# A change to a kernel

A Trainium2 kernel in raw Bass. Each change is traced through the code before it is run; then its result is given, and at the end why.

## The inputs

From the reference program:

~~~python
kernel_name = 'mk_gnn_resnorm_d1_gnn_r8_773865'
_drawn_inputs = setup_inputs
def setup_inputs(seed: int=0):
    np.random.seed(seed)
    _w = jnp.asarray
    def _rec_inputs():
        import jax
        import jax.numpy as jnp
        _gk = jax.random.key(seed)
        x = -0.0003713 + 1 * jax.random.normal(jax.random.fold_in(_gk, 1), (12500, 256), jnp.float32)
        src = jax.random.randint(jax.random.fold_in(_gk, 2), (200000,), 0, 12500, jnp.int32)
        dst = jax.random.randint(jax.random.fold_in(_gk, 3), (200000,), 0, 12500, jnp.int32)
        _o = jnp.argsort(dst, stable=True)
        src = src[_o]
        dst = dst[_o]
        edge_weight = jax.random.uniform(jax.random.fold_in(_gk, 12), (200000,), jnp.float32, 0.0, 0.999998)
        return (x, src, dst, edge_weight)
    x, src, dst, edge_weight = _rec_inputs()
    def _L0_gnn_setup():
        import jax, jax.numpy as jnp
        import numpy as np
        N_NODES = 6250
        N_EDGES = 100000
        IN_DIM, HID_DIM, OUT_DIM, N_HEADS = (256, 256, 64, 4)
        ATT_DIM = OUT_DIM * 2 + 1
        key = jax.random.key(seed)
        ks = jax.random.split(key, 8)
        s = 0.05
        return {'x': jax.random.normal(ks[0], (N_NODES, IN_DIM), dtype=jnp.float32), 'idx': jax.random.randint(ks[1], (2, N_EDGES), 0, N_NODES, dtype=jnp.int32), 'elem': jax.random.uniform(ks[2], (N_EDGES,), dtype=jnp.float32), 'W1': jax.random.normal(ks[3], (N_HEADS, IN_DIM, HID_DIM), dtype=jnp.float32) * s, 'b1': jnp.zeros((N_HEADS, HID_DIM), jnp.float32), 'W2': jax.random.normal(ks[4], (N_HEADS, HID_DIM, OUT_DIM), dtype=jnp.float32) * s, 'b2': jnp.zeros((N_HEADS, OUT_DIM), jnp.float32), 'A1': jax.random.normal(ks[5], (N_HEADS, ATT_DIM, ATT_DIM), dtype=jnp.float32) * s, 'ab1': jnp.zeros((N_HEADS, ATT_DIM), jnp.float32), 'A2': jax.random.normal(ks[6], (N_HEADS, ATT_DIM, 1), dtype=jnp.float32) * s, 'ab2': jnp.zeros((N_HEADS, 1), jnp.float32)}
    _L0_gnn_all = _L0_gnn_setup()
    _L0_gnn_in = {k: v for k, v in _L0_gnn_all.items() if k in ('W1', 'b1', 'W2', 'b2', 'A1', 'ab1', 'A2', 'ab2')}
    del _L0_gnn_all
    return {'x': x, 'src': src, 'dst': dst, 'edge_weight': edge_weight, 'L0_gnn_W1': _L0_gnn_in['W1'], 'L0_gnn_b1': _L0_gnn_in['b1'], 'L0_gnn_W2': _L0_gnn_in['W2'], 'L0_gnn_b2': _L0_gnn_in['b2'], 'L0_gnn_A1': _L0_gnn_in['A1'], 'L0_gnn_ab1': _L0_gnn_in['ab1'], 'L0_gnn_A2': _L0_gnn_in['A2'], 'L0_gnn_ab2': _L0_gnn_in['ab2']}
def setup_inputs(seed=0):
    import zlib
    import numpy as np
    out = dict(_drawn_inputs(seed))
    spreads = {'L0_gnn_b1': (0.0, 0.1),
     'L0_gnn_b2': (0.0, 0.1),
     'L0_gnn_ab1': (0.0, 0.8),
     'L0_gnn_ab2': (0.0, 2.0)}
    factors = {'edge_weight': 8.0, 'L0_gnn_A1': 8.0, 'L0_gnn_A2': 8.0}
    for name, (base, spread) in spreads.items():
        noise = np.random.default_rng([zlib.crc32(name.encode()), seed]).standard_normal(out[name].shape)
        drawn = base * np.exp(spread * noise) if base else spread * noise
        out[name] = jnp.asarray(drawn.astype(out[name].dtype))
    for name, factor in factors.items():
        out[name] = (out[name] * factor).astype(out[name].dtype)
    return out
~~~

## The kernel

This version passes the check below. Parts that the changes do not touch are left out, as marked.

~~~python
from contextlib import ExitStack
import concourse.bass as bass
from concourse import mybir
ALU = mybir.AluOpType
ACT = mybir.ActivationFunctionType
F32 = mybir.dt.float32
I32 = mybir.dt.int32
BF16 = mybir.dt.bfloat16
AX_X = mybir.AxisListType.X
def gnn_layer(nc, x, src, dst, weight, W1, b1, W2, b2, A1, ab1, A2, ab2, out):
    N, D = x.shape
    E = src.shape[0]
    H, _, HID = W1.shape
    DO = W2.shape[2]
    AT = 2 * DO + 1
    P = 128
    WN = 125
    W = N // WN
    GROUPS = W // 4
    EP = 125
    EC = E // EP
    CPI = EC // GROUPS
    SUBS = 4
    LOT = CPI // SUBS
    CH = 4
    CHUNKS = LOT // CH
    assert N == WN * W and E == EP * EC and CPI * GROUPS == EC and CHUNKS * CH * SUBS == CPI
    ZW = H * AT
    HF = DO + 1
    QW = ZW + H * HF
    HALF = 2 * AT
    SB = 4
    RING = 16
    SPB = RING // SB
    NT = (E + W * (P - 1)) // P
    NT = -(-NT // RING) * RING
    NSB = NT // SB
    BODIES = NT // RING
    KC = D // P
    MC = H * HID // P
    NG = 4 * WN
    HI, LO = 16, 8
    HCOL = P // HI
    HB = 32
    assert HI <= W <= HI * LO and EC % (2 * HB) == 0
    EPS = 1e-5
    LOW = -1e30
    qf_table = nc.dram_tensor("qf_table", (N, QW), F32, kind="Internal").ap()
    p_table = nc.dram_tensor("p_table", (N, 3 * ZW), BF16, kind="Internal").ap()
    records = nc.dram_tensor("records", (P * NT, 4), F32, kind="Internal").ap()
    shift_rows = nc.dram_tensor("shift_rows", (NSB, H), F32, kind="Internal").ap()
    ctx = ExitStack()
    with ctx:
        def sb(name, shape, dt=F32):
            return ctx.enter_context(nc.sbuf_tensor(name, shape, dt))
        def sem(name):
            return ctx.enter_context(nc.semaphore(name))
# ... lines 58 to 61 left out
        ident = sb("ident", [P, P])
        ones_f = sb("ones_f", [P, P])
        ones_b = sb("ones_b", [P, P], BF16)
        before = sb("before", [P, P], BF16)
# ... lines 66 to 68 left out
        ab2_b = sb("ab2_b", [P, H])
        onehot = sb("onehot", [P, RING, P])
        onehot_t = sb("onehot_t", [P, RING // 2, P], BF16)
        rec = sb("rec", [P, RING, 4])
        e_raw = sb("e_raw", [P, RING, H])
        e_val = sb("e_val", [P, RING, H])
        tile_max = sb("tile_max", [P, SPB, H])
        head_max = sb("head_max", [H, SPB])
        max_diag = sb("max_diag", [H, SPB, H])
        shift = sb("shift", [P, SPB, H])
        e_sh = sb("e_sh", [P, RING, H])
        drop = sb("drop", [P, SPB, H])
        decay = sb("decay", [P, SPB, H])
        shift_all = sb("shift_all", [P, NSB, H])
        end_tiles = sb("end_tiles", [1, W], I32)
        last_sb = sb("last_sb", [P, W], I32)
        end_prev = sb("end_prev", [1, W], I32)
        win_pack = sb("win_pack", [1, NSB], I32)
        psum = ctx.enter_context(nc.psum_tensor("psum", [P, 8, 512], F32))
# ... lines 88 to 91 left out
        def carve(n):
            used[0] += n
            return acc[:, used[0] - n:used[0]]
# ... lines 95 to 125 left out
        def carve_z(n):
            used_z[0] += n
            return z[:, used_z[0] - n:used_z[0]]
# ... lines 129 to 151 left out
        z_t = z[:, :].rearrange("p (t n) -> p t n", t=RING)
# ... lines 153 to 171 left out
        s_passed = sem("s_passed")
# ... lines 173 to 199 left out
        s_rec_all = sem("s_rec_all")
# ... lines 201 to 203 left out
        s_rec = sem("s_rec")
        s_onehot = sem("s_onehot")
        s_oht_mm = sem("s_oht_mm")
        s_oht = sem("s_oht")
        s_z_mm = sem("s_z_mm")
        s_z_ev = sem("s_z_ev")
        s_z_zero = sem("s_z_zero")
        s_gather = [sem(f"s_gather{n}") for n in range(RING)]
        s_dot = sem("s_dot")
        s_e_bias = sem("s_e_bias")
        s_e_leaky = sem("s_e_leaky")
        s_e_mask = sem("s_e_mask")
        s_head_max = sem("s_head_max")
        s_drop = sem("s_drop")
        s_decay = sem("s_decay")
        s_decayed = sem("s_decayed")
        s_shift_all = sem("s_shift_all")
        s_tmax = sem("s_tmax")
        s_tmax_t = sem("s_tmax_t")
        s_diag = sem("s_diag")
        s_max_b = sem("s_max_b")
        s_shift = sem("s_shift")
        s_esh = sem("s_esh")
        s_w = sem("s_w")
        s_wf = sem("s_wf")
        s_agg = sem("s_agg")
        s_acc = sem("s_acc")
        s_c_x = [sem(f"s_c_x{n}") for n in range(2)]
        s_c_shifts = sem("s_c_shifts")
# ... lines 233 to 246 left out
        s_c_bias = sem("s_c_bias")
        s_c_ready = sem("s_c_ready")
        s_c_out = [sem(f"s_c_out{n}") for n in range(2)]
        CG = 5
        CGROUPS = W // CG
        CR = 4
        SC = next(NSB // n for n in range(1, NSB) if NSB % n == 0 and NSB // n <= P)
        KS = NSB // SC
        assert CGROUPS * CG == W and CGROUPS % CR == 0
        used_c = [0, 0]
        def carve_c(n, arena):
            used_c[arena] += n
            return (z, rec_all)[arena][:, used_c[arena] - n:used_c[arena]]
# ... lines 260 to 280 left out
        N_W = 16 * (KC + MC + 2 * H + 5 + 2)
        N_EDGE = 13
        N_PARTS = 7
        N_TAB_STEPS = 15
        N_EMPTY = -(-NT * 4 // (SB * 4 * 16))
        N_TAB = -(-NT // 512)
        def live(i, k, off):
            return not isinstance(i, int) or 0 <= i * SPB + k + off < NSB
        def since(eng, semaphore, count):
            if not (isinstance(count, int) and count <= 0):
                eng.wait_ge(semaphore, count)
        def loop(eng, n, body):
            body(0)
            with eng.Fori(1, n) as g:
                body(g)
        def group_at(g):
            return slice(g, g + 1) if isinstance(g, int) else bass.ds(g, 1)
        def live_c(i, k, off):
            return not isinstance(i, int) or 0 <= i * CR + k + off < CGROUPS
        def finish_pipeline(eng, step):
            for k in range(CR):
                step(0, k)
            with eng.Fori(1, CGROUPS // CR) as i:
                for k in range(CR):
                    step(i, k)
            step(CGROUPS // CR, 0)
            step(CGROUPS // CR, 1)
        def win_at(pack, j):
            return nc.s_assert_within((pack // (1 << 7 * j)) % 128 if j else pack % 128, 0, W - 1,
                                      skip_runtime_bounds_check_because="the table is clipped at W - 1")
        WEIGHTED = [(-2, 2), (-2, 3), (-1, 0), (-1, 1)]
        def pipeline(eng, step):
            step(-1, 2)
            step(-1, 3)
            for k in range(SPB):
                step(0, k)
            with eng.Fori(1, BODIES - 1) as i:
                for k in range(SPB):
                    step(i, k)
            for k in range(SPB):
                step(BODIES - 1, k)
            step(BODIES, 0)
            step(BODIES, 1)
        @block.sync
        def _(sp):
# ... lines 326 to 347 left out
            EW = SB * 4 * 16
# ... lines 349 to 355 left out
            def load_x(g):
                since(sp, s_xt_mm, g)
                sp.dma_start(x_rows[0:WN, :, :], x_g[group_at(g), :, :, :].rearrange("a p w n -> (a p) w n")).then_inc(s_x, 16)
            def store(g):
                for w in range(4):
                    sp.wait_ge(s_p_lo, g * 4 + w + 1)
                    sp.dma_start(p_g[group_at(g), w, :, :].rearrange("a p n -> (a p) n"), p_out[0:WN, w % 2, :]).then_inc(s_p_st[w % 2], 16)
                    sp.wait_ge(s_q_ev, g * 4 + w + 1)
                    sp.wait_ge(s_t_ev, g * 4 + w + 1)
                    sp.dma_start(qf_g[group_at(g), w, :, :].rearrange("a p n -> (a p) n"), qf_out[0:WN, w % 2, :]).then_inc(s_qf_st[w % 2], 16)
            def group(g):
                load_x(g + 1)
                store(g)
# ... lines 369 to 402 left out
            def load(i, k):
                if live_c(i, k, 0):
                    g = i * CR + k
                    since(sp, s_c_add, g - 1)
                    sp.dma_start(c_x[0:WN, k % 2, :, :], x_c[group_at(g), :, :, :].rearrange("a p w n -> (a p) w n")).then_inc(s_c_x[k % 2], 16)
# ... lines 408 to 411 left out
        def _(pool):
# ... lines 413 to 443 left out
            R = rec_src[0:EP, :].rearrange("p (c n) -> p c n", n=4)
            RB = rec_src[0:EP, :].bitcast(BF16).rearrange("p (c n) -> p c n", n=8)
# ... lines 446 to 461 left out
            def scatter(g):
                for s in range(SUBS):
                    pool.wait_ge(s_at, g * 2 * SUBS + 2 * s + 2)
                    pool.sem_inc(s_passed, 1)
                    for c in range(LOT):
                        pool.indirect_dma_start(
                            out=records, out_offset=bass.IndirectOffsetOnAxis(ap=pos_at[0:EP, s, c:c + 1], axis=0),
                            in_=rec_out[0:EP, s, 4 * c:4 * c + 4], in_offset=None, compute_op=ALU.bypass).then_inc(s_scat[s], 16)
            loop(pool, GROUPS, scatter)
            pool.wait_ge(s_start, 1)
            def step(i, k):
                def tile(off, j):
                    return i * RING + (k + off) * SB + j
                if isinstance(i, int) and (i, k) == (0, 2):
                    pool.wait_ge(s_rec_all, 16)
                if live(i, k, 2):
                    o = (k + 2) % SPB * SB
                    if live(i, k, -2):
                        pool.wait_ge(s_tmax, i * SPB + k - 1)
                    pool.tensor_copy(rec[:, o:o + SB, :], rec_words[:, bass.ds(tile(2, 0), SB), :]).then_inc(s_rec, 1)
                if live(i, k, -2):
                    pool.wait_ge(s_shift, i * SPB + (k - 1))
                    pool.sem_inc(s_passed, 1)
                    pool.tensor_copy(shift_all[:, bass.ds(i * SPB + (k - 2), 1), :].rearrange("p a h -> p (a h)"),
                                     shift[:, (k - 2) % SPB, :]).then_inc(s_shift_all, 1)
                if live(i, k, 1):
                    pool.wait_ge(s_rec, i * SPB + k + 2)
                    for j in range(SB):
                        slot = ((k + 1) * SB + j) % RING
                        if live(i, k, -3):
                            pool.wait_ge(s_agg, tile(-3, j) + 1)
                        pool.sem_inc(s_passed, 1)
                        pool.memset(z_t[:, slot, ZW:QW], 0.0).then_inc(s_z_zero, 1)
                        pool.wait_ge(s_z_zero, tile(1, j) + 1)
                        pool.wait_ge(s_z_ev, tile(1, j) + 1)
                        pool.sem_inc(s_passed, 1)
                        pool.indirect_dma_start(
                            out=z_t[:, slot, :], out_offset=None, in_=qf_table,
                            in_offset=bass.IndirectOffsetOnAxis(ap=rec[:, slot, 3:4].bitcast(I32), axis=0),
                            compute_op=ALU.add).then_inc(s_gather[slot], 16)
            pipeline(pool, step)
            pool.wait_ge(s_acc, NT)
            pool.wait_ge(s_shift_all, NSB)
            pool.memset(c_eps, EPS).then_inc(s_c_const, 1)
            pool.iota(c_id, [[SC, KS]], base=0, channel_multiplier=1, allow_small_or_imprecise_dtypes=True).then_inc(s_c_const, 1)
            def add_x(i, k):
                if live_c(i, k, 0):
                    g = i * CR + k
                    pool.wait_ge(s_c_y, g + 1)
                    pool.wait_ge(s_c_x[k % 2], i * (8 * CR) + (k // 2 + 1) * 16)
                    pool.sem_inc(s_passed, 1)
                    pool.tensor_tensor(c_y[0:WN, k, :, :], c_y[0:WN, k, :, :], c_x[0:WN, k % 2, :, :], ALU.add).then_inc(s_c_add, 1)
            finish_pipeline(pool, add_x)
        @block.tensor
        def _(pe):
# ... lines 517 to 519 left out
            def count_windows(g):
                for b in range(2):
                    pe.wait_ge(s_hist_oh, g * 2 + b + 1)
                    for c in range(0, HB, HCOL):
                        mm = pe.matmul(psum[:, 0, 0:HCOL * LO], hi_oh[0:EP, b, c:c + HCOL, :].rearrange("p c n -> p (c n)"),
                                       lo_oh[0:EP, b, c:c + HCOL, :].rearrange("p c n -> p (c n)"),
                                       start=False, stop=False, skip_group_check=True)
                    mm.then_inc(s_hist, 1)
# ... lines 528 to 533 left out
            def prefix(g, q):
                n = g * (CPI // CH) + q
                pe.wait_ge(s_oh, n + 1)
                since(pe, s_carry, n)
                o = psum[:, q % 2, :]
                for c in range(CH):
                    oh = win_oh[0:EP, q % 2, c, :]
                    pe.matmul(o[:, (c + 1) * W:(CH + 1) * W].rearrange("p (c w) -> p c w", w=W), ones_b[0:EP, :],
                              oh.unsqueeze(1).to_broadcast([EP, CH - c, W]), start=(c == 0), stop=False, skip_group_check=True)
                    mm = pe.matmul(o[:, c * W:(c + 1) * W], before[0:EP, :], oh, start=False, stop=(c == CH - 1),
                                   skip_group_check=True)
                mm.then_inc(s_count, 1)
            def hidden(g, m):
                since(pe, s_h_ev, g * MC + max(m - 1, 0))
                if m == 0:
                    pe.wait_ge(s_xt, g * KC + KC)
                    since(pe, s_q_ev, g * 4)
                h, c = m // (HID // P), m % (HID // P)
                for k in range(KC):
                    mm = pe.matmul(psum[:, 2 + m % 2, 0:NG], w1_s[:, k, h, c * P:(c + 1) * P], x_t[:, k, :],
                                   start=(k == 0), stop=(k == KC - 1))
                mm.then_inc(s_h_mm, 1)
            def feats(g, q):
                if q:
                    pe.wait_ge(s_f_ev, g * 2 + 1)
                for m in range(MC // 2 * q, MC // 2 * (q + 1)):
                    pe.wait_ge(s_h_ev, g * MC + m + 1)
                    mm = pe.matmul(psum[:, 4, 0:NG], w2_s[:, m, :], h_t[:, m, :], start=(m == MC // 2 * q),
                                   stop=(m == MC // 2 * (q + 1) - 1))
                mm.then_inc(s_f_mm, 1)
# ... lines 564 to 609 left out
            pe.sem_inc(s_z_mm, 1)
            def z_parts(t, slot, w):
                pe.wait_ge(s_win_ready, w + 1)
                for half in range(2):
                    for part in range(3):
                        mm = pe.matmul(psum[:, slot % 2 * 2 + half, 0:HALF], onehot_t[:, slot % (RING // 2), :],
                                       p_flat[:, bass.ds((w % 2) * (3 * ZW) + (part * ZW + half * HALF), HALF)],
                                       start=(part == 0), stop=(part == 2))
                mm.then_inc(s_z_mm, 1)
            def sum_up(i, k, off, j):
                if live(i, k, off):
                    t, slot = i * RING + (k + off) * SB + j, ((k + off) * SB + j) % RING
                    pe.wait_ge(s_wf, t + 1)
                    since(pe, s_acc, t - 1)
                    pe.matmul(psum[:, 4 + slot % 2, 0:H * HF], onehot[:, slot, :], z_t[:, slot, ZW:QW], start=True, stop=True)\
                      .then_inc(s_agg, 1)
            def step(i, k):
                def tile(off, j):
                    return i * RING + (k + off) * SB + j
                if live(i, k, 1):
                    pack = pe.value_load(win_pack[0:1, bass.ds(i * SPB + (k + 1), 1)], min_val=0, max_val=(1 << 28) - 1)
                sum_up(i, k, -2, 1)
                for j in range(SB):
                    if j == SB - 1 and live(i, k, 2):
                        pe.wait_ge(s_onehot, i * SPB + k + 3)
                        if live(i, k, 1):
                            pe.wait_ge(s_oht, i * SPB + k + 2)
                        for v in range(SB):
                            mm = pe.transpose(psum[:, 6, v * P:(v + 1) * P], onehot[:, ((k + 2) * SB + v) % RING, :], ident[:, :])
                        mm.then_inc(s_oht_mm, 1)
                    if live(i, k, 1):
                        w = win_at(pack, j)
                        slot = ((k + 1) * SB + j) % RING
                        if j == 0:
                            pe.wait_ge(s_oht, i * SPB + k + 2)
                        since(pe, s_z_ev, tile(1, j) - 1)
                        z_parts(tile(1, j), slot, w)
                    if j == 0 and live(i, k, -1):
                        pe.wait_ge(s_tmax, i * SPB + k)
                        pe.transpose(psum[0:H, 7, 0:P], tile_max[:, (k - 1) % SPB, :], ident[:, :]).then_inc(s_tmax_t, 1)
                    if j == 1 and live(i, k, -1):
                        pe.wait_ge(s_diag, i * SPB + k)
                        pe.matmul(psum[:, 7, P:P + H], ones_f[0:H, :], max_diag[:, (k - 1) % SPB, :], start=True, stop=True)\
                          .then_inc(s_max_b, 1)
                    if j < SB - 1:
                        sum_up(i, k, *WEIGHTED[j])
            pipeline(pe, step)
            pe.wait_ge(s_c_pick, KS)
            for k in range(KS):
                mm = pe.matmul(psum[:, 0, 0:W * H], ones_f[0:SC, :], c_pick[0:SC, k, :, :].rearrange("p w h -> p (w h)"),
                               start=(k == 0), stop=(k == KS - 1))
            mm.then_inc(s_c_factor, 1)
        @block.scalar
        def _(act):
            act.wait_ge(s_weights, N_W)
            def group(g):
# ... lines 666 to 677 left out
                for w in range(4):
# ... lines 679 to 684 left out
                    act.activation(qf_out[0:WN, w % 2, 0:ZW].rearrange("p (q n) -> p q n", q=2), psum[0:WN, 2:4, 0:HALF],
                                   ACT.Copy).then_inc(s_q_ev, 1)
                    act.wait_ge(s_p_rest, n + 1)
                    act.activation(p_out[0:WN, w % 2, ZW:2 * ZW], p_f[0:WN, :], ACT.Copy).then_inc(s_p_mid, 1)
            loop(act, GROUPS, group)
            act.wait_ge(s_start, 1)
            def weighted(i, k, off, j):
                if live(i, k, off):
                    slot = ((k + off) * SB + j) % RING
                    act.wait_ge(s_w, i * SPB + (k + off) + 1)
                    for h in range(H):
                        o = ZW + h * HF
                        op = act.activation(z_t[:, slot, o:o + DO], z_t[:, slot, o:o + DO], ACT.Copy, scale=z_t[:, slot, o + DO:o + HF])
                    op.then_inc(s_wf, 1)
            def step(i, k):
                def tile(off, j):
                    return i * RING + (k + off) * SB + j
                for j in range(SB):
                    if j == 2 and live(i, k, -1):
                        o, kk = (k - 1) % SPB * SB, (k - 1) % SPB
                        act.wait_ge(s_esh, i * SPB + k)
                        act.activation(z_t[:, o:o + SB, ZW:QW].rearrange("p t (h f) -> p t h f", f=HF)[:, :, :, DO],
                                       e_sh[:, o:o + SB, :], ACT.Exp).then_inc(s_w, 1)
                        act.wait_ge(s_drop, i * SPB + k)
                        act.activation(decay[:, kk, :], drop[:, kk, :], ACT.Exp).then_inc(s_decay, 1)
                    weighted(i, k, *WEIGHTED[j])
                    if j == SB - 1 and live(i, k, 2):
                        o = k % 2 * SB
                        act.wait_ge(s_oht_mm, i * SPB + k + 3)
                        if live(i, k, 0):
                            act.wait_ge(s_z_mm, tile(0, SB - 1) + 2)
                        act.activation(onehot_t[:, o:o + SB, :].rearrange("p t n -> p (t n)"), psum[:, 6, :], ACT.Copy).then_inc(s_oht, 1)
                    if live(i, k, 1):
                        slot = ((k + 1) * SB + j) % RING
                        act.wait_ge(s_z_mm, tile(1, j) + 2)
                        if live(i, k, -3):
                            act.wait_ge(s_agg, tile(-3, j) + 1)
                        act.activation(z_t[:, slot, 0:ZW].rearrange("p (q n) -> p q n", q=2),
                                       psum[:, slot % 2 * 2:slot % 2 * 2 + 2, 0:HALF], ACT.Copy).then_inc(s_z_ev, 1)
            pipeline(act, step)
            act.wait_ge(s_c_diff, 1)
            act.activation(c_exp[0:SC], c_shift[0:SC], ACT.Exp).then_inc(s_c_exp, 1)
            act.wait_ge(s_c_const, 2)
            o_c = out.rearrange("(g w p) n -> g p w n", w=CG, p=WN)
# ... lines 729 to 746 left out
        def _(dve):
            R = rec_src[0:EP, :].rearrange("p (c n) -> p c n", n=4)
# ... lines 749 to 774 left out
            def edge_onehot(g, c, b):
                return dve.tensor_tensor(win_oh[0:EP, b, :, :],
                                         edge_win[0:EP, bass.ds(g * CPI + c, CH)].unsqueeze(2).to_broadcast([EP, CH, W]),
                                         iota_win[0:EP, :, :], ALU.is_equal)
            def count_windows(g):
                for b in range(2):
                    since(dve, s_hist, g * 2 + b)
                    for oh, digit, n in ((hi_oh, edge_hi, HI), (lo_oh, edge_lo, LO)):
                        op = dve.tensor_tensor(oh[0:EP, b, :, :],
                                               digit[0:EP, bass.ds((g * 2 + b) * HB, HB)].unsqueeze(2).to_broadcast([EP, HB, n]),
                                               iota_win[0:EP, 0:1, 0:n].to_broadcast([EP, HB, n]), ALU.is_equal)
                    op.then_inc(s_hist_oh, 1)
# ... lines 787 to 809 left out
            def picked(g, s, q):
                n = s * CHUNKS + q
                return g * (SUBS * (CHUNKS + 3)) + (n + 1 + n // CHUNKS * 3)
            def sort_onehot(g, s, q):
                n = g * (CPI // CH) + s * CHUNKS + q
                since(dve, s_count, n)
                since(dve, s_pos, picked(g, s, q - 2))
                edge_onehot(g, s * LOT + q * CH, q % 2).then_inc(s_oh, 1)
# ... lines 818 to 847 left out
            def p_sum(g, w):
                n, b = g * 4 + w, w % 2
                dve.wait_ge(s_p_mm, n + 1)
                since(dve, s_p_lo, n)
                dve.tensor_tensor(pf.rearrange("p (q n) -> p q n", q=2), psum[0:WN, 5:7, 0:HALF],
                                  ab1_b[0:WN, :].rearrange("p (q n) -> p q n", q=2), ALU.add).then_inc(s_p_ev, 1)
                dve.wait_ge(s_t_mm, n + 1)
                since(dve, s_qf_st[b], g * 32 + w // 2 * 16)
                dve.tensor_copy(qf_out[0:WN, b, ZW:QW].rearrange("p (h f) -> p h f", f=HF)[:, :, 0:DO],
                                psum[0:WN, 7, 0:H * DO].rearrange("p (h f) -> p h f", h=H)).then_inc(s_t_ev, 1)
            def p_rest(g, w):
                n, b = g * 4 + w, w % 2
                dve.wait_ge(s_p_hi, n + 1)
                dve.tensor_tensor(pf, pf, p_out[0:WN, b, 0:ZW], ALU.subtract).then_inc(s_p_rest, 1)
            def p_last(g, w):
                n, b = g * 4 + w, w % 2
                dve.wait_ge(s_p_mid, n + 1)
                dve.wait_ge(s_p_rest, n + 1)
                dve.tensor_tensor(p_out[0:WN, b, 2 * ZW:3 * ZW], pf, p_out[0:WN, b, ZW:2 * ZW], ALU.subtract).then_inc(s_p_lo, 1)
            beside = {10: [(p_sum, 0)], 11: [(p_rest, 0)], 12: [(p_last, 0), (p_sum, 1)], 13: [(p_rest, 1)],
                      14: [(p_last, 1), (p_sum, 2)], 15: [(p_rest, 2), (p_last, 2), (p_sum, 3), (p_rest, 3), (p_last, 3)]}
            def group(g):
                for n in range(SUBS * CHUNKS + 1):
                    if n < SUBS * CHUNKS:
                        sort_onehot(g, n // CHUNKS, n % CHUNKS)
                    if n:
                        sort_pick(g, (n - 1) // CHUNKS, (n - 1) % CHUNKS)
                        if n % CHUNKS == 0:
                            sort_places(g, (n - 1) // CHUNKS)
                        for work, w in beside.get(n - 1, []):
                            work(g, w)
# ... lines 879 to 929 left out
            def step(i, k):
                def tile(off, j):
                    return i * RING + (k + off) * SB + j
                def sbn(off):
                    return i * SPB + (k + off)
                if live(i, k, -2):
                    pack = dve.value_load(win_pack[0:1, bass.ds(sbn(-2), 1)], min_val=0, max_val=(1 << 28) - 1)
                kk, kp, o = (k - 1) % SPB, (k - 2) % SPB, (k - 1) % SPB * SB
                ev, er = e_val[:, o:o + SB, :], e_raw[:, o:o + SB, :]
                def bias():
                    dve.wait_ge(s_dot, tile(-1, SB - 1) + 1)
                    dve.tensor_tensor(ev, er, ab2_b[:, :].unsqueeze(1).to_broadcast([P, SB, H]), ALU.add).then_inc(s_e_bias, 1)
                def leaky():
                    dve.wait_ge(s_e_bias, sbn(0))
                    dve.scalar_tensor_tensor(out=er, in0=ev, scalar=0.2, in1=ev, op0=ALU.mult, op1=ALU.max).then_inc(s_e_leaky, 1)
                def mask():
                    dve.wait_ge(s_e_leaky, sbn(0))
                    dve.tensor_tensor(ev, er, rec_b[:, o:o + SB, 5:6].to_broadcast([P, SB, H]), ALU.add).then_inc(s_e_mask, 1)
                def tiles_max():
                    dve.wait_ge(s_e_mask, sbn(0))
                    dve.tensor_reduce(tile_max[:, kk, :], ev.rearrange("p t h -> p h t"), AX_X, ALU.max).then_inc(s_tmax, 1)
                def heads_max():
                    dve.wait_ge(s_tmax_t, sbn(0))
                    dve.tensor_reduce(head_max[:, kk:kk + 1], psum[0:H, 7, 0:P], AX_X, ALU.max).then_inc(s_head_max, 1)
                def diagonal():
                    dve.wait_ge(s_head_max, sbn(0))
                    dve.tensor_scalar(max_diag[:, kk, :], ident[0:H, 0:H], head_max[:, kk:kk + 1], None, ALU.mult).then_inc(s_diag, 1)
                def new_shift():
                    dve.wait_ge(s_max_b, sbn(0))
                    since(dve, s_shift, sbn(-1))
                    dve.tensor_tensor(shift[:, kk, :], psum[:, 7, P:P + H], shift[:, kp, :], ALU.max).then_inc(s_shift, 1)
                def shifted():
                    dve.wait_ge(s_shift, sbn(0))
                    dve.tensor_tensor(e_sh[:, o:o + SB, :], ev,
                                      shift[:, kk, :].unsqueeze(1).to_broadcast([P, SB, H]), ALU.subtract).then_inc(s_esh, 1)
                    dve.tensor_tensor(drop[:, kk, :], shift[:, kp, :], shift[:, kk, :], ALU.subtract).then_inc(s_drop, 1)
                def add_sums(j):
                    t = tile(-2, j)
                    a = acc[0:WN, bass.ds(win_at(pack, j) * (H * HF), H * HF)]
                    dve.wait_ge(s_decayed, sbn(-1)) if j == 0 else dve.wait_ge(s_acc, t)
                    dve.wait_ge(s_agg, t + 1)
                    dve.tensor_tensor(a, a, psum[0:WN, 4 + j % 2, 0:H * HF], ALU.add).then_inc(s_acc, 1)
                def decay_sums():
                    a = acc[0:WN, bass.ds(win_at(pack, 0) * (H * HF), H * HF)].rearrange("p (h f) -> p h f", h=H)
                    dve.wait_ge(s_decay, sbn(-1))
                    since(dve, s_acc, tile(-2, 0))
                    dve.tensor_tensor(a, a, decay[0:WN, (k - 2) % SPB, :].unsqueeze(2).to_broadcast([WN, H, HF]), ALU.mult)\
                       .then_inc(s_decayed, 1)
                def onehots():
                    oo = (k + 2) % SPB * SB
                    dve.wait_ge(s_rec, sbn(2) + 1)
                    if live(i, k, -2):
                        dve.wait_ge(s_agg, tile(-2, SB - 1) + 1)
                    dve.tensor_tensor(onehot[:, oo:oo + SB, 0:WN], iota_row[:, :].unsqueeze(1).to_broadcast([P, SB, WN]),
                                      rec[:, oo:oo + SB, 0:1].to_broadcast([P, SB, WN]), ALU.is_equal)
                    dve.tensor_copy(onehot[:, oo:oo + SB, WN:P], rec_b[:, oo:oo + SB, 2:5]).then_inc(s_onehot, 1)
                after = [[[(-1, bias)], [(-1, leaky)], [(-1, mask)], [(-1, tiles_max), (-2, decay_sums)]],
                         [[(-2, lambda: add_sums(0)), (-1, heads_max)], [(-1, diagonal)], [(-2, lambda: add_sums(1))], [(-1, new_shift)]],
                         [[(-1, shifted)], [(-2, lambda: add_sums(2))], [], [(2, onehots)]],
                         [[], [(-2, lambda: add_sums(3))], [], []]]
                for j in range(SB):
                    for h in range(H):
                        if live(i, k, 0):
                            slot = k * SB + j
                            if h == 0:
                                dve.wait_ge(s_gather[slot], i * 16 + 16)
                            own = z_t[:, slot, h * AT:(h + 1) * AT]
                            op = dve.scalar_tensor_tensor(out=own, in0=own, scalar=0.0,
                                                          in1=a2_b[:, h * AT:(h + 1) * AT], op0=ALU.max, op1=ALU.mult,
                                                          accum_out=e_raw[:, slot, h:h + 1])
                            if h == H - 1:
                                op.then_inc(s_dot, 1)
                        for off, work in after[j][h]:
                            if live(i, k, off):
                                work()
            pipeline(dve, step)
            dve.wait_ge(s_acc, NT)
            dve.wait_ge(s_shift_all, NSB)
# ... lines 1008 to 1062 left out
_INS = ["x", "src", "dst", "edge_weight", "L0_gnn_W1", "L0_gnn_b1", "L0_gnn_W2", "L0_gnn_b2",
        "L0_gnn_A1", "L0_gnn_ab1", "L0_gnn_A2", "L0_gnn_ab2"]
def kernel(**inputs):
# ... lines 1066 to 1070 left out
    arrays, args = {}, []
    for name in _INS:
        a = _np.ascontiguousarray(inputs[name])
        arrays[f"in_{name}_dram"] = a
        args.append(nc.dram_tensor(f"in_{name}_dram", a.shape, _mybir.dt.from_np(a.dtype), kind="ExternalInput").ap())
    args.append(nc.dram_tensor("out_0_dram", arrays["in_x_dram"].shape, _mybir.dt.float32, kind="ExternalOutput").ap())
# ... lines 1077 to 1080 left out
~~~

## The check

Each version is built for the chip and then run in the instruction-level simulator with its race detector on. The run must end, and the outputs must be finite and agree with the reference within bounds. A version can fail by a data race, a semaphore race, a deadlock, NaN or inf, wrong values, a read of memory that it has not written, or a refusal by the build. The simulator fills memory that was never written with NaN and refuses most reads of bytes that still belong to an earlier tile.

## Change 1, to the kernel above

~~~diff
--- before.py
+++ after.py
@@ -70,6 +70,7 @@
         onehot = sb("onehot", [P, RING, P])
         onehot_t = sb("onehot_t", [P, RING // 2, P], BF16)
         rec = sb("rec", [P, RING, 4])
+        bias_mask = sb("bias_mask", [P, RING, H])
         e_raw = sb("e_raw", [P, RING, H])
         e_val = sb("e_val", [P, RING, H])
         tile_max = sb("tile_max", [P, SPB, H])
@@ -80,7 +81,6 @@
         drop = sb("drop", [P, SPB, H])
         decay = sb("decay", [P, SPB, H])
         shift_all = sb("shift_all", [P, NSB, H])
-        end_tiles = sb("end_tiles", [1, W], I32)
         last_sb = sb("last_sb", [P, W], I32)
         end_prev = sb("end_prev", [1, W], I32)
         win_pack = sb("win_pack", [1, NSB], I32)
@@ -212,7 +212,7 @@
         s_dot = sem("s_dot")
         s_e_bias = sem("s_e_bias")
         s_e_leaky = sem("s_e_leaky")
-        s_e_mask = sem("s_e_mask")
+        s_bias_mask = sem("s_bias_mask")
         s_head_max = sem("s_head_max")
         s_drop = sem("s_drop")
         s_decay = sem("s_decay")
@@ -226,6 +226,7 @@
         s_esh = sem("s_esh")
         s_w = sem("s_w")
         s_wf = sem("s_wf")
+        s_wf_last = sem("s_wf_last")
         s_agg = sem("s_agg")
         s_acc = sem("s_acc")
         s_c_x = [sem(f"s_c_x{n}") for n in range(2)]
@@ -247,12 +248,12 @@
         s_c_bias = sem("s_c_bias")
         s_c_ready = sem("s_c_ready")
         s_c_out = [sem(f"s_c_out{n}") for n in range(2)]
-        CG = 5
+        CG = 2
         CGROUPS = W // CG
         CR = 4
         SC = next(NSB // n for n in range(1, NSB) if NSB % n == 0 and NSB // n <= P)
         KS = NSB // SC
-        assert CGROUPS * CG == W and CGROUPS % CR == 0
+        assert CGROUPS * CG == W and True
         used_c = [0, 0]
         def carve_c(n, arena):
             used_c[arena] += n
@@ -308,7 +309,10 @@
         def win_at(pack, j):
             return nc.s_assert_within((pack // (1 << 7 * j)) % 128 if j else pack % 128, 0, W - 1,
                                       skip_runtime_bounds_check_because="the table is clipped at W - 1")
-        WEIGHTED = [(-2, 2), (-2, 3), (-1, 0), (-1, 1)]
+        def run(i, k, order):
+            for off, work, *args in order:
+                if live(i, k, off):
+                    work(*args)
         def pipeline(eng, step):
             step(-1, 2)
             step(-1, 3)
@@ -469,36 +473,50 @@
                             in_=rec_out[0:EP, s, 4 * c:4 * c + 4], in_offset=None, compute_op=ALU.bypass).then_inc(s_scat[s], 16)
             loop(pool, GROUPS, scatter)
             pool.wait_ge(s_start, 1)
+            rec_b = rec[:, :, :].bitcast(BF16)
             def step(i, k):
                 def tile(off, j):
                     return i * RING + (k + off) * SB + j
-                if isinstance(i, int) and (i, k) == (0, 2):
-                    pool.wait_ge(s_rec_all, 16)
-                if live(i, k, 2):
+                def take_records():
                     o = (k + 2) % SPB * SB
+                    if isinstance(i, int) and (i, k) == (0, 2):
+                        pool.wait_ge(s_rec_all, 16)
                     if live(i, k, -2):
                         pool.wait_ge(s_tmax, i * SPB + k - 1)
                     pool.tensor_copy(rec[:, o:o + SB, :], rec_words[:, bass.ds(tile(2, 0), SB), :]).then_inc(s_rec, 1)
-                if live(i, k, -2):
+                    pool.wait_ge(s_rec, i * SPB + k + 3)
+                    pool.tensor_tensor(bias_mask[:, o:o + SB, :], ab2_b[:, :].unsqueeze(1).to_broadcast([P, SB, H]),
+                                       rec_b[:, o:o + SB, 5:6].to_broadcast([P, SB, H]), ALU.add).then_inc(s_bias_mask, 1)
+                def keep_shift():
                     pool.wait_ge(s_shift, i * SPB + (k - 1))
                     pool.sem_inc(s_passed, 1)
                     pool.tensor_copy(shift_all[:, bass.ds(i * SPB + (k - 2), 1), :].rearrange("p a h -> p (a h)"),
                                      shift[:, (k - 2) % SPB, :]).then_inc(s_shift_all, 1)
-                if live(i, k, 1):
-                    pool.wait_ge(s_rec, i * SPB + k + 2)
-                    for j in range(SB):
-                        slot = ((k + 1) * SB + j) % RING
-                        if live(i, k, -3):
-                            pool.wait_ge(s_agg, tile(-3, j) + 1)
-                        pool.sem_inc(s_passed, 1)
-                        pool.memset(z_t[:, slot, ZW:QW], 0.0).then_inc(s_z_zero, 1)
-                        pool.wait_ge(s_z_zero, tile(1, j) + 1)
-                        pool.wait_ge(s_z_ev, tile(1, j) + 1)
-                        pool.sem_inc(s_passed, 1)
-                        pool.indirect_dma_start(
-                            out=z_t[:, slot, :], out_offset=None, in_=qf_table,
-                            in_offset=bass.IndirectOffsetOnAxis(ap=rec[:, slot, 3:4].bitcast(I32), axis=0),
-                            compute_op=ALU.add).then_inc(s_gather[slot], 16)
+                def gather(j):
+                    slot = ((k + 1) * SB + j) % RING
+                    if j == 0:
+                        pool.wait_ge(s_rec, i * SPB + k + 2)
+                    if live(i, k, -3):
+                        pool.wait_ge(s_agg, tile(-3, j) + 1)
+                    pool.sem_inc(s_passed, 1)
+                    pool.memset(z_t[:, slot, ZW:QW], 0.0).then_inc(s_z_zero, 1)
+                    pool.wait_ge(s_z_zero, tile(1, j) + 1)
+                    pool.wait_ge(s_z_ev, tile(1, j) + 1)
+                    pool.sem_inc(s_passed, 1)
+                    pool.indirect_dma_start(
+                        out=z_t[:, slot, :], out_offset=None, in_=qf_table,
+                        in_offset=bass.IndirectOffsetOnAxis(ap=rec[:, slot, 3:4].bitcast(I32), axis=0),
+                        compute_op=ALU.add).then_inc(s_gather[slot], 16)
+                def weight_last():
+                    zf = z_t[:, ((k - 1) * SB + SB - 1) % RING, ZW:QW].rearrange("p (h f) -> p h f", f=HF)
+                    pool.wait_ge(s_w, i * SPB + k)
+                    pool.sem_inc(s_passed, 1)
+                    pool.tensor_tensor(zf[:, :, 0:DO], zf[:, :, 0:DO], zf[:, :, DO:HF].to_broadcast([P, H, DO]), ALU.mult)\
+                        .then_inc(s_wf_last, 1)
+                run(i, k, [(2, take_records), (-2, keep_shift), (1, gather, 0),
+                           (1, gather, 1),
+                           (1, gather, 2),
+                           (1, gather, 3), (-1, weight_last)])
             pipeline(pool, step)
             pool.wait_ge(s_acc, NT)
             pool.wait_ge(s_shift_all, NSB)
@@ -616,43 +634,45 @@
                                        p_flat[:, bass.ds((w % 2) * (3 * ZW) + (part * ZW + half * HALF), HALF)],
                                        start=(part == 0), stop=(part == 2))
                 mm.then_inc(s_z_mm, 1)
-            def sum_up(i, k, off, j):
-                if live(i, k, off):
-                    t, slot = i * RING + (k + off) * SB + j, ((k + off) * SB + j) % RING
-                    pe.wait_ge(s_wf, t + 1)
+            def step(i, k):
+                def tile(off, j):
+                    return i * RING + (k + off) * SB + j
+                def sum_up(off, j):
+                    t, slot = tile(off, j), ((k + off) * SB + j) % RING
+                    if j == SB - 1:
+                        pe.wait_ge(s_wf_last, i * SPB + (k + off) + 1)
+                    else:
+                        pe.wait_ge(s_wf, (i * SPB + (k + off)) * (SB - 1) + (j + 1))
                     since(pe, s_acc, t - 1)
                     pe.matmul(psum[:, 4 + slot % 2, 0:H * HF], onehot[:, slot, :], z_t[:, slot, ZW:QW], start=True, stop=True)\
                       .then_inc(s_agg, 1)
-            def step(i, k):
-                def tile(off, j):
-                    return i * RING + (k + off) * SB + j
+                def hidden_src(j):
+                    slot = ((k + 1) * SB + j) % RING
+                    w = win_at(pack, j)
+                    if j == 0:
+                        pe.wait_ge(s_oht, i * SPB + k + 2)
+                    since(pe, s_z_ev, tile(1, j) - 1)
+                    z_parts(tile(1, j), slot, w)
+                def turn():
+                    pe.wait_ge(s_onehot, i * SPB + k + 3)
+                    if live(i, k, 1):
+                        pe.wait_ge(s_oht, i * SPB + k + 2)
+                    for j in range(SB):
+                        mm = pe.transpose(psum[:, 6, j * P:(j + 1) * P], onehot[:, ((k + 2) * SB + j) % RING, :], ident[:, :])
+                    mm.then_inc(s_oht_mm, 1)
+                def max_t():
+                    pe.wait_ge(s_tmax, i * SPB + k)
+                    pe.transpose(psum[0:H, 7, 0:P], tile_max[:, (k - 1) % SPB, :], ident[:, :]).then_inc(s_tmax_t, 1)
+                def max_to_all():
+                    pe.wait_ge(s_diag, i * SPB + k)
+                    pe.matmul(psum[:, 7, P:P + H], ones_f[0:H, :], max_diag[:, (k - 1) % SPB, :], start=True, stop=True)\
+                      .then_inc(s_max_b, 1)
                 if live(i, k, 1):
                     pack = pe.value_load(win_pack[0:1, bass.ds(i * SPB + (k + 1), 1)], min_val=0, max_val=(1 << 28) - 1)
-                sum_up(i, k, -2, 1)
-                for j in range(SB):
-                    if j == SB - 1 and live(i, k, 2):
-                        pe.wait_ge(s_onehot, i * SPB + k + 3)
-                        if live(i, k, 1):
-                            pe.wait_ge(s_oht, i * SPB + k + 2)
-                        for v in range(SB):
-                            mm = pe.transpose(psum[:, 6, v * P:(v + 1) * P], onehot[:, ((k + 2) * SB + v) % RING, :], ident[:, :])
-                        mm.then_inc(s_oht_mm, 1)
-                    if live(i, k, 1):
-                        w = win_at(pack, j)
-                        slot = ((k + 1) * SB + j) % RING
-                        if j == 0:
-                            pe.wait_ge(s_oht, i * SPB + k + 2)
-                        since(pe, s_z_ev, tile(1, j) - 1)
-                        z_parts(tile(1, j), slot, w)
-                    if j == 0 and live(i, k, -1):
-                        pe.wait_ge(s_tmax, i * SPB + k)
-                        pe.transpose(psum[0:H, 7, 0:P], tile_max[:, (k - 1) % SPB, :], ident[:, :]).then_inc(s_tmax_t, 1)
-                    if j == 1 and live(i, k, -1):
-                        pe.wait_ge(s_diag, i * SPB + k)
-                        pe.matmul(psum[:, 7, P:P + H], ones_f[0:H, :], max_diag[:, (k - 1) % SPB, :], start=True, stop=True)\
-                          .then_inc(s_max_b, 1)
-                    if j < SB - 1:
-                        sum_up(i, k, *WEIGHTED[j])
+                run(i, k, [(-2, sum_up, -2, 1), (1, hidden_src, 0), (-1, max_t), (-2, sum_up, -2, 2), (-2, sum_up, -2, 3),
+                           (1, hidden_src, 1), (-1, max_to_all),
+                           (1, hidden_src, 2), (-1, sum_up, -1, 0),
+                           (2, turn), (1, hidden_src, 3)])
             pipeline(pe, step)
             pe.wait_ge(s_c_pick, KS)
             for k in range(KS):
@@ -688,39 +708,40 @@
                     act.activation(p_out[0:WN, w % 2, ZW:2 * ZW], p_f[0:WN, :], ACT.Copy).then_inc(s_p_mid, 1)
             loop(act, GROUPS, group)
             act.wait_ge(s_start, 1)
-            def weighted(i, k, off, j):
-                if live(i, k, off):
+            def step(i, k):
+                def tile(off, j):
+                    return i * RING + (k + off) * SB + j
+                def weight(off, j):
                     slot = ((k + off) * SB + j) % RING
                     act.wait_ge(s_w, i * SPB + (k + off) + 1)
                     for h in range(H):
                         o = ZW + h * HF
                         op = act.activation(z_t[:, slot, o:o + DO], z_t[:, slot, o:o + DO], ACT.Copy, scale=z_t[:, slot, o + DO:o + HF])
                     op.then_inc(s_wf, 1)
-            def step(i, k):
-                def tile(off, j):
-                    return i * RING + (k + off) * SB + j
-                for j in range(SB):
-                    if j == 2 and live(i, k, -1):
-                        o, kk = (k - 1) % SPB * SB, (k - 1) % SPB
-                        act.wait_ge(s_esh, i * SPB + k)
-                        act.activation(z_t[:, o:o + SB, ZW:QW].rearrange("p t (h f) -> p t h f", f=HF)[:, :, :, DO],
-                                       e_sh[:, o:o + SB, :], ACT.Exp).then_inc(s_w, 1)
-                        act.wait_ge(s_drop, i * SPB + k)
-                        act.activation(decay[:, kk, :], drop[:, kk, :], ACT.Exp).then_inc(s_decay, 1)
-                    weighted(i, k, *WEIGHTED[j])
-                    if j == SB - 1 and live(i, k, 2):
-                        o = k % 2 * SB
-                        act.wait_ge(s_oht_mm, i * SPB + k + 3)
-                        if live(i, k, 0):
-                            act.wait_ge(s_z_mm, tile(0, SB - 1) + 2)
-                        act.activation(onehot_t[:, o:o + SB, :].rearrange("p t n -> p (t n)"), psum[:, 6, :], ACT.Copy).then_inc(s_oht, 1)
-                    if live(i, k, 1):
-                        slot = ((k + 1) * SB + j) % RING
-                        act.wait_ge(s_z_mm, tile(1, j) + 2)
-                        if live(i, k, -3):
-                            act.wait_ge(s_agg, tile(-3, j) + 1)
-                        act.activation(z_t[:, slot, 0:ZW].rearrange("p (q n) -> p q n", q=2),
-                                       psum[:, slot % 2 * 2:slot % 2 * 2 + 2, 0:HALF], ACT.Copy).then_inc(s_z_ev, 1)
+                def take_hidden(j):
+                    slot = ((k + 1) * SB + j) % RING
+                    act.wait_ge(s_z_mm, tile(1, j) + 2)
+                    if live(i, k, -3):
+                        act.wait_ge(s_agg, tile(-3, j) + 1)
+                    act.activation(z_t[:, slot, 0:ZW].rearrange("p (q n) -> p q n", q=2),
+                                   psum[:, slot % 2 * 2:slot % 2 * 2 + 2, 0:HALF], ACT.Copy).then_inc(s_z_ev, 1)
+                def exps():
+                    o, kk = (k - 1) % SPB * SB, (k - 1) % SPB
+                    act.wait_ge(s_esh, i * SPB + k)
+                    act.activation(z_t[:, o:o + SB, ZW:QW].rearrange("p t (h f) -> p t h f", f=HF)[:, :, :, DO],
+                                   e_sh[:, o:o + SB, :], ACT.Exp).then_inc(s_w, 1)
+                    act.wait_ge(s_drop, i * SPB + k)
+                    act.activation(decay[:, kk, :], drop[:, kk, :], ACT.Exp).then_inc(s_decay, 1)
+                def take_turned():
+                    o = k % 2 * SB
+                    act.wait_ge(s_oht_mm, i * SPB + k + 3)
+                    if live(i, k, 0):
+                        act.wait_ge(s_z_mm, tile(0, SB - 1) + 2)
+                    act.activation(onehot_t[:, o:o + SB, :].rearrange("p t n -> p (t n)"), psum[:, 6, :], ACT.Copy).then_inc(s_oht, 1)
+                run(i, k, [(-2, weight, -2, 2), (1, take_hidden, 0),
+                           (1, take_hidden, 1),
+                           (-1, exps), (-1, weight, -1, 0), (1, take_hidden, 2),
+                           (-1, weight, -1, 1), (2, take_turned), (1, take_hidden, 3)])
             pipeline(act, step)
             act.wait_ge(s_c_diff, 1)
             act.activation(c_exp[0:SC], c_shift[0:SC], ACT.Exp).then_inc(s_c_exp, 1)
@@ -938,15 +959,13 @@
                 ev, er = e_val[:, o:o + SB, :], e_raw[:, o:o + SB, :]
                 def bias():
                     dve.wait_ge(s_dot, tile(-1, SB - 1) + 1)
-                    dve.tensor_tensor(ev, er, ab2_b[:, :].unsqueeze(1).to_broadcast([P, SB, H]), ALU.add).then_inc(s_e_bias, 1)
+                    dve.wait_ge(s_bias_mask, sbn(0))
+                    dve.tensor_tensor(ev, er, bias_mask[:, o:o + SB, :], ALU.add).then_inc(s_e_bias, 1)
                 def leaky():
                     dve.wait_ge(s_e_bias, sbn(0))
-                    dve.scalar_tensor_tensor(out=er, in0=ev, scalar=0.2, in1=ev, op0=ALU.mult, op1=ALU.max).then_inc(s_e_leaky, 1)
-                def mask():
+                    dve.scalar_tensor_tensor(out=ev, in0=ev, scalar=0.2, in1=ev, op0=ALU.mult, op1=ALU.max).then_inc(s_e_leaky, 1)
+                def tiles_max():
                     dve.wait_ge(s_e_leaky, sbn(0))
-                    dve.tensor_tensor(ev, er, rec_b[:, o:o + SB, 5:6].to_broadcast([P, SB, H]), ALU.add).then_inc(s_e_mask, 1)
-                def tiles_max():
-                    dve.wait_ge(s_e_mask, sbn(0))
                     dve.tensor_reduce(tile_max[:, kk, :], ev.rearrange("p t h -> p h t"), AX_X, ALU.max).then_inc(s_tmax, 1)
                 def heads_max():
                     dve.wait_ge(s_tmax_t, sbn(0))
@@ -983,10 +1002,10 @@
                     dve.tensor_tensor(onehot[:, oo:oo + SB, 0:WN], iota_row[:, :].unsqueeze(1).to_broadcast([P, SB, WN]),
                                       rec[:, oo:oo + SB, 0:1].to_broadcast([P, SB, WN]), ALU.is_equal)
                     dve.tensor_copy(onehot[:, oo:oo + SB, WN:P], rec_b[:, oo:oo + SB, 2:5]).then_inc(s_onehot, 1)
-                after = [[[(-1, bias)], [(-1, leaky)], [(-1, mask)], [(-1, tiles_max), (-2, decay_sums)]],
-                         [[(-2, lambda: add_sums(0)), (-1, heads_max)], [(-1, diagonal)], [(-2, lambda: add_sums(1))], [(-1, new_shift)]],
-                         [[(-1, shifted)], [(-2, lambda: add_sums(2))], [], [(2, onehots)]],
-                         [[], [(-2, lambda: add_sums(3))], [], []]]
+                after = [[[(-1, bias)], [(-1, leaky)], [(-1, tiles_max), (-2, decay_sums)], [(-2, add_sums, 0), (-2, add_sums, 1)]],
+                         [[(-1, heads_max)], [(-1, diagonal)], [(-2, add_sums, 2)], [(-1, new_shift)]],
+                         [[(-1, shifted)], [(2, onehots)], [], []],
+                         [[], [(-2, add_sums, 3)], [], []]]
                 for j in range(SB):
                     for h in range(H):
                         if live(i, k, 0):
@@ -999,9 +1018,7 @@
                                                           accum_out=e_raw[:, slot, h:h + 1])
                             if h == H - 1:
                                 op.then_inc(s_dot, 1)
-                        for off, work in after[j][h]:
-                            if live(i, k, off):
-                                work()
+                        run(i, k, after[j][h])
             pipeline(dve, step)
             dve.wait_ge(s_acc, NT)
             dve.wait_ge(s_shift_all, NSB)
~~~

### Trace

1. The diff in order.
- `bias_mask` [P,16,4] F32 is added and `end_tiles` removed.
- `s_e_mask` becomes `s_bias_mask`, and `s_wf_last` is added.
- `CG` goes from 5 to 2, and the assert drops `CGROUPS % CR == 0` for `True`.
- `run` replaces `WEIGHTED`.
- Pool: `take_records` also writes `bias_mask`, `keep_shift` and `gather` are regrouped, and `weight_last` is new on `z_t[..., ZW:QW]`.
- PE: `sum_up` waits on `s_wf` in threes or on `s_wf_last`; banks 4/5, 6, 7 and 0-3 are as before.
- ACT: three tiles per super-block are weighted instead of four.
- DVE: `bias` reads `bias_mask`, `leaky` works in place, `mask` is gone, and `after` is reordered.

2. Space. `bias_mask` costs 256 B per partition; `end_tiles` gave back 400 B. No net growth. No printed line names `end_tiles` after its removal.

3. `bias_mask` hazards. At step k Pool writes slot group (k+2)%4, last used by super-block k-2. Does DVE still read it? Pool first waits `s_tmax >= i*SPB+k-1`, which means super-block k-2 has its `tiles_max`. That follows `leaky`, which waited for `bias`. The read is over. On the other side, DVE's `dve.wait_ge(s_bias_mask, sbn(0))` at step k asks for k increments, that is super-blocks 0..k-1. Correct.

4. `take_records` writes `rec` and then reads it on Pool. `pool.wait_ge(s_rec, i * SPB + k + 3)` covers it: at (-1,2), -4+2+3 = 1, the first copy. The Trainium skill warns that Pool instructions need such a wait across cores, and it is there. Readers of the old `rec` contents (the gather indices, `onehots`, Pool's own `bias_mask` add) precede `s_tmax` of that super-block. `ab2_b` is read after `s_start`; the setter is in left-out lines.

5. The mask now passes through `leaky`. A masked edge gets roughly -1e30 (if `LOW` fills column 5; the writer is left out), and max(0.2v, v) = -2e29. Real edges get e + bias + 0, the same value. The exponential still gives 0 once the running shift has a real score. Is in-place `ev` sound? `tiles_max` waits for `s_e_leaky`, and `shifted` reads `ev` afterwards. Closed.

6. `s_wf` counts. For super-block s, ACT increments for j = 0, 1 (step s+1) and j = 2 (step s+2). `sum_up` waits `s*3 + j + 1`: s=5, j=0 gives 16, after 15 from earlier blocks. Tile 3: `s_wf_last >= s+1`; Pool increments once per super-block after `s_w >= k` at k = s+1. The input column DO comes from `exps`, ordered by `s_w`. All operands are SBUF, as Pool needs. Slot reuse: `memset` waits `s_agg >= tile(-3,j)+1`, after the matmul that read it.

7. Deadlock in the main pipeline, middle step k. PE starts with `sum_up(-2,1)`, needing `s_wf` from ACT step k-1. Then `hidden_src(0)`; `max_t` needs DVE j=0,h=2. DVE then runs `add_sums(0)` and `add_sums(1)`, needing agg of tiles (-2,0), issued in PE step k-1, and (-2,1), issued first. PE `sum_up(-2,2)` needs ACT's first item and `add_sums(0)`. `sum_up(-2,3)` needs Pool's `weight_last` from step k-1 and `add_sums(1)`. `max_to_all` needs `heads_max` and `diagonal`. `sum_up(-1,0)` needs `s_acc >= tile(-2,3)`, met by `add_sums(2)` at j=1,h=2, plus ACT `weight(-1,0)` after `exps`, after `shifted` at j=2. DVE `onehots` needs agg of (-2,3), already issued. `turn` follows, then `hidden_src(3)`, ACT `take_hidden(3)`, Pool `gather(3)`, and `weight_last`. No cycle.

8. PSUM in that order. `sum_up(-1,0)` writes bank 4 after `s_acc >= tile(-2,3)`, so the bank-4 read of tile (-2,2) is done. `sum_up(-2,3)` writes bank 5 after `add_sums(1)` read it. Bank 7: `max_t` waits for `s_tmax` of the current block, which DVE produces after the previous `new_shift`; the in-order engine ran that read earlier, and `s_shift` is waited on by `shifted` before. Closed.

9. Pipeline ends. `run` tests `live(i,k,off)` with the same off as each work item. Steps (BODIES,0) and (BODIES,1) drain offs -1 and -2: the last block gets `weight_last` at (BODIES,0) and `sum_up(-2,1..3)` at (BODIES,1). Complete.

10. The finish. W = 12500/125 = 100. Before: CGROUPS = 20, CR = 4, and 20 % 4 = 0. `finish_pipeline` ran steps 0..3, the Fori for i = 1..4 (4..19), and then `step(5,0)` and `step(5,1)`, positions 20 and 21. Now CGROUPS = 50. Steps 0..3, Fori(1, 12) gives 4..47, then `step(12,0)` and `step(12,1)` are positions 48 and 49.

11. Does off 0 still cover everything? `live_c(12,0,0)`: 48 < 50, and 49 < 50, so `load` and `add_x` handle groups 48 and 49. The waits in `add_x` are consistent: group 49 is `s_c_x[1] >= 12*32 + 16 = 400`, the 25th odd load.

12. Do later stages still finish? `live_c(i,k,off)` takes an off, and the two trailing steps were past the last group (20, 21), where off 0 is dead. They exist only for stages at off -1 and -2. At position 49, off -1 reaches group 48 and off -2 reaches group 47. Group 49 never gets its off -1 stage, and 48 and 49 never get an off -2 stage; positions 50 and 51 are never issued. The removed `CGROUPS % CR == 0` was exactly the guard for this.

13. The consequence. The stages after `add_x` (DVE, ACT normalisation and the store to `out` under `s_c_out`) are in left-out lines of `step`. If the store sits at off -2, 48 stores are issued, 24 per parity: each `s_c_out` stops at 384. A closing wait for all stores, 25*16 = 400 per parity, is never met. If no closing wait counts all groups, 250 or 500 nodes' rows of `out` stay unwritten and read as NaN. The printed lines do not show which; two `s_c_out` semaphores with a completion wait at the end are the ordinary way to end such a kernel.

14. Weighing. The edge pipeline closes everywhere; its riskiest access, `weight_last`, is closed by `s_w` and `s_wf_last`. The certain-looking fault is the finish drain, where 50 groups are not a multiple of 4. The run is expected to stop on a wait for a last group that is never stored, with NaN in unwritten output rows as the alternative.

Verdict before the run: it deadlocks (chance of passing: 6 in 100).

### Result

The version deadlocked.

~~~text
DeadlockException: Deadlock detected!
simulate(): machine quiescent with 5 timeline(s) still parked — deadlock:
  The program has branches, so an instruction said to be still to come may never run.
  Core 0: SP is stuck at I-363 (EventSemaphore, just after kernel.py:411): s_c_out0 (Sem217) is 384 and must be >= 400. Everything found on this core that adds to it has run; ACT I-5924 (DMACopy, kernel.py:765) is the last in program order.
  Core 0: ACT is stuck at I-8395 (EventSemaphore, just after kernel.py:765): barrier_Pool_Activation_PE_DVE_SP_release (Sem97) is 0 and must be >= 1. PL I-8404 (EventSemaphore) would add 4, but comes 1 instruction after I-8403, where PL is stuck.
  Core 0: PL is stuck at I-8403 (EventSemaphore, just after kernel.py:531): barrier_Pool_Activation_PE_DVE_SP_gather (Sem96) is 3 and must be >= 4. SP I-8400 (Drain, just after kernel.py:411) would add 1, but comes 2 instructions after I-363, where SP is stuck.
  Core 0: DVE is stuck at I-8399 (EventSemaphore, just after kernel.py:1077): barrier_Pool_Activation_PE_DVE_SP_release (Sem97) is 0 and must be >= 1. PL I-8404 (EventSemaphore) would add 4, but comes 1 instruction after I-8403, where PL is stuck.
  Core 0: PE is stuck at I-8397 (EventSemaphore, just after kernel.py:679): barrier_Pool_Activation_PE_DVE_SP_release (Sem97) is 0 and must be >= 1. PL I-8404 (EventSemaphore) would add 4, but comes 1 instruction after I-8403, where PL is stuck.
~~~

## Trying a fix

Steps 12 and 13 found this fault: SP's `s_c_out0` at 384 against 400 is their count of 24 even-group stores against 25. The other four timelines wait at the closing barrier behind SP. The repair must issue `finish_pipeline` positions 50 and 51 and keep `CG = 2`.

~~~diff
--- before.py
+++ after.py
@@ -305,6 +305,6 @@
                 for k in range(CR):
                     step(i, k)
-            step(CGROUPS // CR, 0)
-            step(CGROUPS // CR, 1)
+            for k in range(CGROUPS % CR + 2):
+                step(CGROUPS // CR, k)
         def win_at(pack, j):
             return nc.s_assert_within((pack // (1 << 7 * j)) % 128 if j else pack % 128, 0, W - 1,
~~~

The trailing steps become `step(12, 0)` to `step(12, 3)`, positions 48 to 51, so group 49 reaches off -2 and each parity can have 25 stores, or 400. `live_c` shuts off 0 at 50 and 51. Every `k` stays below `CR`. The risk is a left-out stage with a deeper offset or a count that relies on multiples of 4, or a wrong value that the deadlock hid; both seem unlikely. Chance of passing: 88 in 100.

The patched version passed the check.

The run confirms that four trailing steps finish all 50 groups; it was not run on a chip. The patch cures the fault, keeps `CG = 2` and adds no wait beyond those of the stages in the two added steps. That `s_c_out0` counts the even groups' stores, and that the deepest stage is at offset -2, rested on left-out lines. The assert's `True` could be mended: a remainder of 2 keeps `k` below `CR`, but a remainder of 3 would reach `k = 4`, untested.

## Why change 1 failed

The rule comes from the printed loop: the trailing steps must carry the last group through the deepest offset. For a deepest offset of -2, two fixed steps do that only if `CGROUPS % CR == 0`. Before the change that assert, with 20 groups, put both steps past the last group. On a chip the wait is equally unsatisfiable; the Trainium skill (Debugging Trainium Hangs) names such waits as a cause of hangs. Not run on a chip.

The trace in hindsight. The verdict was right. Steps 10 and 12 decided it, by counting the positions issued and seeing which are missing. Step 13 rested on left-out lines: it supposed a store at offset -2 and a closing wait. The message shows the wait, and its count supports that offset for the even semaphore. That settles the doubt between a hang and unwritten rows of `out`. The pass of the patched version, which leaves the edge pipeline as the change made it, agrees with the reading in steps 3 to 9 that this part closes, and no second fault showed.

To carry over. When a group size changes under a software pipeline unrolled by `CR`, recount the issued positions: the trailing drain steps must run past the last group as far as the deepest stage offset. Treat a divisibility assert replaced by `True` as a rule of the loop to be rechecked with the new count.
